# A change to a kernel

A Trainium2 kernel in raw Bass. Each change is traced through the code before it is run; then its result is given, and at the end why.

## The inputs

From the reference program:

~~~python
kernel_name = 'mk_gps_d4_gnn_r32_4ba3d9'
~~~

The reference program's inputs, by name, type and shape:

~~~text
x: float32 [3125, 256]
src: int32 [50000]
dst: int32 [50000]
edge_attr_128: float32 [50000, 128]
edge_type_2: int32 [50000]
L0_gnn_W1: float32 [256, 256]
L0_gnn_att_src1: float32 [4, 64]
L0_gnn_att_dst1: float32 [4, 64]
L0_gnn_b1: float32 [256]
L0_gnn_W2: float32 [256, 256]
L0_gnn_att_src2: float32 [4, 64]
L0_gnn_att_dst2: float32 [4, 64]
L0_gnn_b2: float32 [256]
L0_mix_Wq: float32 [256, 256]
L0_mix_bq: float32 [256]
L0_mix_Wk: float32 [256, 256]
L0_mix_bk: float32 [256]
L0_mix_Wv: float32 [256, 256]
L0_mix_bv: float32 [256]
L0_mix_Wfc: float32 [256, 256]
L0_mix_bfc: float32 [256]
L0_ffn_gate_w: float32 [256, 8]
L0_ffn_gate_b: float32 [8]
L0_ffn_W1: float32 [8, 256, 512]
L0_ffn_b1: float32 [8, 512]
L0_ffn_W2: float32 [8, 512, 256]
L0_ffn_b2: float32 [8, 256]
L1_gnn_W1: float32 [256, 256]
L1_gnn_W2: float32 [256, 256]
L1_mix_w_qkv: float32 [256, 768]
L1_mix_b_qkv: float32 [768]
L1_mix_kln_g: float32 [32]
L1_mix_kln_b: float32 [32]
L1_mix_vln_g: float32 [32]
L1_mix_vln_b: float32 [32]
L1_mix_w1: float32 [256, 256]
L1_mix_b1: float32 [256]
L1_mix_w2: float32 [256, 256]
L1_mix_b2: float32 [256]
L1_ffn_gate_w: float32 [256, 8]
L1_ffn_gate_b: float32 [8]
L1_ffn_w1: float32 [8, 256, 1024]
L1_ffn_b1: float32 [8, 1024]
L1_ffn_w2: float32 [8, 1024, 256]
L1_ffn_b2: float32 [8, 256]
L2_gnn_Wn: float32 [256, 256]
L2_gnn_bn: float32 [256]
L2_gnn_We: float32 [256, 128]
L2_gnn_be: float32 [256]
L2_gnn_attn: float32 [1, 1, 256]
L2_mix_W_qkv: float32 [256, 384]
L2_mix_W_out: float32 [128, 256]
L2_mix_b_out: float32 [256]
L2_ffn_gate_w: float32 [256, 16]
L2_ffn_gate_b: float32 [16]
L2_ffn_w1: float32 [16, 256, 512]
L2_ffn_b1: float32 [16, 512]
L2_ffn_w2: float32 [16, 512, 256]
L2_ffn_b2: float32 [16, 256]
L2_ffn_gamma: float32 [256]
L2_ffn_beta: float32 [256]
L3_gnn_Wk: float32 [2, 256, 256]
L3_gnn_Wq: float32 [2, 256, 256]
L3_gnn_Wv: float32 [2, 256, 256]
L3_gnn_Wa: float32 [2, 256, 256]
L3_gnn_Watt: float32 [2, 32, 2, 8, 8]
L3_gnn_Wmsg: float32 [2, 32, 2, 8, 8]
L3_gnn_pri: float32 [2, 32, 2]
L3_gnn_skip: float32 [2]
L3_mix_w_qkv: float32 [1536, 256]
L3_mix_w_out: float32 [256, 512]
L3_mix_b_out: float32 [256]
L3_ffn_router_w: float32 [8, 256]
L3_ffn_w1: float32 [8, 256, 256]
L3_ffn_b1: float32 [8, 256]
L3_ffn_w2: float32 [8, 256, 256]
L3_ffn_b2: float32 [8, 256]
~~~

## The kernel

This version passes the check below. Parts that the changes do not touch are left out, as marked.

~~~python
from contextlib import ExitStack
import concourse.bass as bass
from concourse import mybir
F32 = mybir.dt.float32
BF16 = mybir.dt.bfloat16
I32 = mybir.dt.int32
U32 = mybir.dt.uint32
ALU = mybir.AluOpType
ACT = mybir.ActivationFunctionType
AX = mybir.AxisListType
N, D, E = 3125, 256, 50000
P = 125
# ... lines 13 to 15 left out
TE = 416
# ... lines 17 to 29 left out
def later(i, n=2):
    return not isinstance(i, int) or i >= n
def piped(eng, count, stages, unroll=4):
    first = -(-(max(lag for lag, _ in stages) + unroll) // unroll) * unroll
    def step(i, u):
        for lag, body in stages:
            if not isinstance(i, int) or 0 <= i - lag < count:
                body(i - lag, (u - lag) % unroll)
    for i in range(first):
        step(i, i % unroll)
    last = count // unroll * unroll
    with eng.Fori(first // unroll, last // unroll) as k:
        for u in range(unroll):
            step(unroll * k + u, u)
    for i in range(last, count + max(lag for lag, _ in stages)):
        step(i, i % unroll)
class Core:
# ... lines 47 to 49 left out
    def dram(self, name, shape, dt=F32):
        return self.nc.dram_tensor(name, shape, dt, kind="Internal").ap()
class Phase:
    def __init__(self, core, name):
        self.core, self.nc, self.name = core, core.nc, name
# ... lines 55 to 76 left out
    core.ident = keep.sb("ident", [128, 128])
    core.ones = keep.sb("ones", [128, 128])
    core.tri = keep.sb("tri", [128, 128])
    core.low = keep.sb("low", [128, 128])
    core.iota = keep.sb("iota", [128, 128])
    core.iotap = keep.sb("iotap", [128, 1])
    core.minusp = keep.sb("minusp", [128, 1])
# ... lines 84 to 99 left out
def sort_edges(core, keep):
    ins = core.ins
    core.e_src = keep.sb("e_src", [128, TE], I32)
    core.e_srct = keep.sb("e_srct", [128, TE], I32)
    core.e_row = keep.sb("e_row", [128, TE])
    core.e_minusrow = keep.sb("e_minusrow", [128, TE])
    core.e_loc = keep.sb("e_loc", [128, TE])
    core.e_first = keep.sb("e_first", [128, TE])
    core.t_dst = keep.sb("t_dst", [104, 4])
    core.t_open = keep.sb("t_open", [104, 4])
    core.e_ee = keep.sb("e_ee", [128, TE])
    core.e_blk = keep.sb("e_blk", [1, TE], I32)
    core.locrow = core.dram("locrow", (TE * 128,))
    core.locrow16 = core.dram("locrow16", (TE * 128,), BF16)
    core.resets = core.dram("resets", (2, TE, 128))
    core.chain = core.dram("chain", (3, 2 * TE))
# ... lines 116 to 122 left out
    with Phase(core, "prep") as keep2:
        dstc = keep2.sb("dst", [P, ER])
        hic = keep2.sb("hi", [P, ER])
        loc = keep2.sb("lo", [P, ER])
# ... lines 127 to 141 left out
        with Phase(core, "digits") as ph:
# ... lines 143 to 193 left out
            def _(act):
                for i in range(2):
                    act.wait_ge(turned, i + 1)
                    act.copy(rowsb[:, i, :, :], pt[:, :, :]).then_inc(rows_out, 1)
# ... lines 198 to 219 left out
        with Phase(core, "count") as ph:
# ... lines 221 to 223 left out
            total = ph.sb("total", [P, NT])
# ... lines 225 to 237 left out
            def _(pe):
# ... lines 239 to 249 left out
                pe.matmul(ph_b[:, :], core.tri[0:P, 0:P], total[:, :], start=True, stop=True)
                pe.matmul(ph_c[:, :], core.ones[0:P, 0:P], total[:, :], start=True, stop=True).then_inc(ranked, 1)
            @block.vector
            def _(v):
# ... lines 254 to 264 left out
                v.tensor_copy(total[:, :], ph_t[:, :]).then_inc(copied, 1)
# ... lines 266 to 276 left out
        with Phase(core, "place") as ph:
# ... lines 278 to 286 left out
            stage = ph.sb("stage", [P, 4, G, 4], I32)
# ... lines 288 to 300 left out
            def _(sp):
                def load(g, b):
                    if later(g):
# ... lines 304 to 309 left out
            def _(pe):
# ... lines 311 to 321 left out
                piped(pe, NGU, [(0, count), (1, look)])
            @block.vector
            def _(v):
# ... lines 325 to 328 left out
                def hots(g, b):
                    v.wait_ge(rows_in[b % 2], 32 * (g // 2 + 1) if isinstance(g, int) else 16 * (g - b % 2 + 2))
                    if later(g, 4):
# ... lines 332 to 346 left out
                def run_on(j):
                    def body(g, b):
# ... lines 349 to 352 left out
                        if j or later(g, 1):
# ... lines 354 to 358 left out
                def score(g, b):
                    v.wait_ge(attr_in[b % 2], 16 * (g // 2 + 1) if isinstance(g, int) else 8 * (g - b % 2 + 2))
# ... lines 361 to 367 left out
                def place(g, b):
# ... lines 369 to 375 left out
                    if later(g, 4):
                        v.wait_ge(scat[b], G * 16 * (g // 4) if isinstance(g, int) else G * 4 * (g - b))
                    v.tensor_copy(pos[:, b, :], posf2[:, :])
                    v.tensor_copy(stage[:, b, :, 0:3], rec[:, bass.ds(g * G, G), 0:3])
                    v.tensor_scalar(stage[:, b, :, 3].bitcast(F32), ee[:, b, :], wea[:, 128:129], None, ALU.add)
                    v.drain()
                    v.sem_inc(placed, 1)
                piped(v, NGU, [(0, hots), (1, score), (2, place)] + [s for j in range(G) for s in (same(j), run_on(j))] + [(0, ranks)])
# ... lines 384 to 391 left out
            def _(gp):
                gp.iota(io[:, :], [[1, TE]], 0, 0, allow_small_or_imprecise_dtypes=True).then_inc(counted, 1)
                def scatter(g, b):
                    gp.wait_ge(placed, g + 1)
                    gp.nop(nofuse=True)
                    for j in range(G):
                        gp.indirect_dma_start(recs, bass.IndirectOffsetOnAxis(ap=pos[:, b, j:j + 1].bitcast(U32), axis=0),
                                              stage[:, b, j, :], None).then_inc(scat[b], 16)
# ... lines 400 to 402 left out
    with Phase(core, "cols") as ph:
        R, J = 104, 4
# ... lines 405 to 533 left out
def edge_pass(core, name, kind, H, CT, acc, refs, crow, table, idx, look=None):
    nc = core.nc
    NCH, R, HT = TE // CT, CT * H, CT // 2
    NB = 8 if kind == "ee" else 4
    NM = 2 if kind == "hgt" else 4
    W = table.shape[1]
    F = D if kind == "hgt" else 0
    X = F + D
    WO = D + H + (H if kind == "gat" else 0)
    QT = 1 if kind == "ee" else CT // 4
    LT = BF16 if kind == "gat" else F32
    with Phase(core, name) as ph:
        ix = ph.sb("ix", [128, 2 * NB, CT], I32)
        g = ph.sb("g", [128, NB, CT, max(F + WO, W)])
        here = ph.sb("here", [128, 2, CT, P + 1])
        stage = ph.sb("stage", [P + 1, 2, CT, WO])
# ... lines 550 to 558 left out
        if kind != "ee":
            hot = ph.sb("hot", [128, 2, CT * 128], LT)
            found = ph.psum("found", [128, 2, 512])
        if kind == "gat":
# ... lines 563 to 565 left out
        if kind == "ee":
            ex = ph.sb("ex", [128, 2, CT])
        s_ix, s_parts = ph.sem("ix"), ph.sem("parts")
        s_g = [ph.sem(f"g{b}") for b in range(NB)]
        s_loc = [ph.sem(f"loc{b}") for b in range(2)]
        s_mask = [ph.sem(f"mask{b}") for b in range(NM)]
        s_kept = [ph.sem(f"kept{b}") for b in range(4)]
        s_hot, s_found, s_prod, s_raw, s_rows, s_top, s_back, s_x, s_ex, s_msg, s_here, s_out, s_staged, s_added = (
            ph.sem(n) for n in ("hot", "found", "prod", "raw", "rows", "top", "back", "x", "ex", "msg", "here", "out", "staged", "added"))
        block = ph.block()
        def every(k, b, n, per):
            return per * (k // n + 1) if isinstance(k, int) else per // n * (k - b % n + n)
        @block.gpsimd
        def _(gp):
            def indices(k, b):
                gp.tensor_copy(ix[:, b, :], idx[:, bass.ds(k * CT, CT)]).then_inc(s_ix, 1)
            def gather(k, b):
                if later(k, NB):
                    gp.wait_ge(s_out, CT * (k - NB + 1))
                gp.wait_ge(s_ix, k + 1)
                gp.nop(nofuse=True)
                for j in range(CT):
                    gp.indirect_dma_start(g[:, b % NB, j, 0:W], None, table,
                                          bass.IndirectOffsetOnAxis(ap=ix[:, b, j:j + 1].bitcast(U32), axis=0)).then_inc(s_g[b % NB], 16)
            piped(gp, NCH, [(0, indices), (1, gather)], 2 * NB)
        @block.sync
        def _(sp):
            def load_masks(k, b):
                if later(k, NM):
                    sp.wait_ge(s_top, k - NM + 1)
                    sp.nop(nofuse=True)
                for i in range(2):
                    sp.dma_start(masks[:, b % NM, i, :], core.resets[i, bass.ds(k * CT, CT), :].unsqueeze(1).to_broadcast([CT, H, 128])
                                 ).then_inc(s_mask[b % NM], 16)
            def load_locs(k, b):
                if later(k):
                    sp.wait_ge(s_found, k - 1)
                    sp.nop(nofuse=True)
                sp.dma_start(hot[:, b % 2, :], (core.locrow16 if kind == "gat" else core.locrow)[bass.ds(k * CT * 128, CT * 128)].partition_broadcast(128)).then_inc(s_loc[b % 2], 16)
            def keep(h):
                def body(k, b):
                    sp.wait_ge(s_staged, CT * k + HT * (h + 1))
                    sp.dma_start(crow[bass.ds(k * CT + h * HT, HT), :].unsqueeze(0), stage[P:P + 1, b % 2, h * HT:h * HT + HT, 0:D + H]).then_inc(s_kept[h + 2 * (b % 2)], 16)
                return body
            if kind == "hgt":
                piped(sp, NCH, [(0, load_locs), (0, load_masks), (3, keep(0)), (3, keep(1))])
            else:
                piped(sp, NCH, [(0, load_masks)] + ([(1, load_locs)] if kind == "gat" else []) + [(4, keep(0)), (4, keep(1))])
            for q in range(4):
                sp.wait_ge(s_kept[q], 8 * NCH)
        @block.tensor
        def _(pe):
            def find(k, b):
                pe.wait_ge(s_hot, k + 1)
                if isinstance(k, int) and k == 0:
                    pe.wait_ge(s_parts, 1)
                if later(k):
                    pe.wait_ge(s_raw, k - 1)
                for j in range(CT):
                    if j % 4 == 0:
                        blks = blocks_of(core, mybir.EngineType.PE, k * CT + j, 4)
                    mm = pe.matmul(found[:, b % 2, j * 3 * H:(j + 1) * 3 * H], hot[0:P, b % 2, 128 * j:128 * j + 128],
                                   parts[:, bass.ds(blks[j % 4], 1), :, :].rearrange("p o h s -> p (o h s)"), start=True, stop=True)
                mm.then_inc(s_found, 1)
            asked = [None] * CT
            def whose(k, b):
                asked[:] = blocks_of(core, mybir.EngineType.PE, k * CT, CT)
            def queries(k, b):
                blks = list(asked)
                pe.wait_ge(s_hot, k + 1)
                if later(k, 1):
                    pe.wait_ge(s_prod, k)
                for h in range(2):
                    for j in range(HT):
                        mm = pe.matmul(found[:, h, j * D:j * D + D], hot[0:P, b % 2, 128 * (h * HT + j):128 * (h * HT + j) + 128],
                                       look[:, bass.ds(blks[h * HT + j], 1), :].rearrange("p o c -> p (o c)"), start=True, stop=True)
                mm.then_inc(s_found, 1)
            def turn(k, b):
                pe.wait_ge(s_raw, k + 1)
                if later(k, 1):
                    pe.wait_ge(s_top, k)
                pe.transpose(rows[:, 0:128], raw[:, b % 2, :, :].rearrange("p t h -> p (t h)"), core.ident[:, :]).then_inc(s_rows, 1)
            def turn_back(k, b):
                pe.wait_ge(s_top, k + 1)
                if later(k, 1):
                    pe.wait_ge(s_x, k)
                pe.nop(nofuse=True)
                pe.transpose(back[:, 0:R], top[:, b % 2, :], core.ident[0:R, 0:R]).then_inc(s_back, 1)
            def total(h):
                def body(k, b):
                    if h == 0:
                        pe.wait_ge(s_here, QT * (k + 1))
                        if kind != "ee":
# ... lines 659 to 671 stand in the diff
        def _(act):
            def one_hot(k, b):
                act.wait_ge(s_loc[b % 2], every(k, b, 2, 16))
                act.activation(hot[:, b % 2, :], hot[:, b % 2, :], ACT.Abs, bias=core.minusp[:, 0:1])
                act.drain()
                act.activation(hot[:, b % 2, :], hot[:, b % 2, :], ACT.Relu, bias=core.ones[:, 0:1], scale=-1.0).then_inc(s_hot, 1)
            def rows_here(k, b):
                if later(k):
                    act.wait_ge(s_out, CT * (k - 1))
                for t in range(CT):
                    act.activation(here[:, b % 2, t, :], core.iota[:, 0:P + 1], ACT.Abs, bias=core.e_minusrow[:, bass.ds(k * CT + t, 1)])
                act.drain()
                act.activation(here[:, b % 2, :, :], here[:, b % 2, :, :], ACT.Relu, bias=core.ones[:, 0:1], scale=-1.0).then_inc(s_here, 1)
            def exponent(k, b):
                act.wait_ge(s_x, k + 1)
                to = ex[:, b % 2, :].unsqueeze(2) if kind == "ee" else g[:, b, :, X:X + H]
                act.activation(to, x[:, b % 2, :, :], ACT.Exp).then_inc(s_ex, 1)
            def take(h):
# ... lines 690 to 699 stand in the diff
            elif kind == "hgt":
                piped(act, NCH, [(3, take(0)), (3, take(1)), (2, exponent), (0, one_hot), (1, rows_here)], NB)
            else:
                piped(act, NCH, [(1, take(0)), (0, exponent), (1, take(1))], NB)
        @block.vector
        def _(v):
            if kind == "gat":
                v.tensor_copy(parts[:, :, :, 0], look)
                v.drain()
                v.tensor_tensor(left[:, 0, :, :], look, parts[:, :, :, 0], ALU.subtract)
                v.drain()
                v.tensor_copy(parts[:, :, :, 1], left[:, 0, :, :])
                v.drain()
                v.tensor_tensor(left[:, 1, :, :], left[:, 0, :, :], parts[:, :, :, 1], ALU.subtract)
                v.drain()
                v.tensor_copy(parts[:, :, :, 2], left[:, 1, :, :]).then_inc(s_parts, 1)
            v.memset(acc[:, :, 0:WO], 0.0)
            v.drain()
            def score(k, b):
                v.wait_ge(s_g[b], every(k, b, NB, 16 * CT))
                if later(k):
                    v.wait_ge(s_back, k - 1)
                    v.wait_ge(s_x, k - 1)
                r = raw[:, b % 2, :, :]
                if kind == "gat":
                    v.wait_ge(s_found, k + 1)
                    v.tensor_reduce(sums[:, :, :], found[:, b % 2, 0:3 * R].rearrange("p (t h s) -> p t h s", h=H, s=3), AX.X, ALU.add)
                    v.drain()
                    v.tensor_tensor(sums[:, :, :], sums[:, :, :], g[:, b, :, D:D + H], ALU.add)
                    v.drain()
                    v.scalar_tensor_tensor(out=r, in0=sums[:, :, :], scalar=0.2, in1=sums[:, :, :], op0=ALU.mult, op1=ALU.max).then_inc(s_raw, 1)
                elif kind == "ee":
                    e = g[:, b, :, D + 1:D + 2]
                    v.tensor_tensor(e, e, core.e_ee[:, bass.ds(k * CT, CT)].unsqueeze(2), ALU.add)
                    v.drain()
                    v.scalar_tensor_tensor(out=r, in0=e, scalar=0.01, in1=e, op0=ALU.mult, op1=ALU.max).then_inc(s_raw, 1)
                else:
                    v.wait_ge(s_found, k + 1)
                    kw = g[:, b, :, 0:D]
                    v.tensor_tensor(kw, kw, found[:, :, :].rearrange("p h (t c) -> p (h t) c", c=D), ALU.mult).then_inc(s_prod, 1)
                    v.drain()
                    v.tensor_reduce(r, g[:, b, :, 0:D].rearrange("p t (h d) -> p t h d", h=H), AX.X, ALU.add).then_inc(s_raw, 1)
            def scan(k, b):
                v.wait_ge(s_rows, k + 1)
                v.wait_ge(s_mask[b % NM], every(k, b, NM, 32))
                if later(k):
                    v.wait_ge(s_back, k - 1)
                v.tensor_tensor_scan(fwd[:, :], masks[:, b % NM, 0, :], rows[:, 0:128], -BIG, ALU.add, ALU.max)
            def scan_back(k, b):
                v.drain()
                v.tensor_tensor_scan(top[:, b % 2, ::-1], masks[:, b % NM, 1, ::-1], fwd[:, ::-1], -BIG, ALU.add, ALU.max).then_inc(s_top, 1)
            def edges_here(q):
                def body(k, b):
                    if q == 0 and later(k):
                        v.wait_ge(s_out, CT * (k - 1))
                    v.tensor_tensor(here[:, b % 2, 4 * q:4 * q + 4, :], core.iota[:, 0:P + 1].unsqueeze(1).to_broadcast([128, 4, P + 1]),
                                    core.e_row[:, bass.ds(k * CT + 4 * q, 4)].unsqueeze(2).to_broadcast([128, 4, P + 1]), ALU.is_equal
                                    ).then_inc(s_here, 1)
                return body
            def weighed_here(q):
                def body(k, b):
                    if q == 0:
                        v.wait_ge(s_ex, k + 1)
                        if later(k):
                            v.wait_ge(s_out, CT * (k - 1))
                    for t in (2 * q, 2 * q + 1):
                        ins = v.tensor_scalar(here[:, b % 2, t, :], core.iota[:, 0:P + 1], core.e_row[:, bass.ds(k * CT + t, 1)], ex[:, b % 2, t:t + 1],
                                              ALU.is_equal, ALU.mult)
                    if q == 3:
                        ins.then_inc(s_here, 1)
                return body
            def less(k, b):
                v.wait_ge(s_back, k + 1)
                if later(k):
                    v.wait_ge(s_ex, k - 1)
                if kind == "gat":
                    v.tensor_tensor(g[:, b, :, D + H:WO], backv, core.e_first[:, bass.ds(k * CT, CT)].unsqueeze(2).to_broadcast([128, CT, H]), ALU.mult)
                v.tensor_tensor(x[:, b % 2, :, :], raw[:, b % 2, :, :], backv, ALU.subtract).then_inc(s_x, 1)
                v.tensor_copy(refs[:, :, bass.ds(k, 1)].rearrange("r s o -> r (s o)"), top[:, b % 2, 0:128:127])
            def weigh(q):
                def body(k, b):
                    if q == 0:
                        v.wait_ge(s_ex, k + 1)
                    m = g[:, b, 4 * q:4 * q + 4, F:X].rearrange("p g (h d) -> p g h d", h=H)
                    v.tensor_tensor(m, m, g[:, b, 4 * q:4 * q + 4, X:X + H].unsqueeze(3).to_broadcast([128, 4, H, D // H]), ALU.mult).then_inc(s_msg, 1)
                return body
            blks = [None] * CT
            def add(t):
                def body(k, b):
                    n = HT if kind != "hgt" else CT
                    if t % n == 0:
                        blks[t:t + n] = blocks_of(core, mybir.EngineType.DVE, k * CT + t, n)
                    v.wait_ge(s_staged, CT * k + t + 1)
# ... lines 793 to 799 stand in the diff
                piped(v, NCH, [now(score), add(4), now(scan), add(5), now(scan_back), add(6), now(edges_here(0)), add(7), now(edges_here(1)),
                               add(0), now(less), add(1), now(weigh(0)), add(2), now(weigh(1)), add(3)], NB)
            elif kind == "ee":
                piped(v, NCH, [now(score), add(4), now(scan), add(5), now(scan_back), add(6), now(less), add(7), now(weighed_here(0)), add(0),
                               now(weighed_here(1)), add(1), now(weighed_here(2)), add(2), now(weighed_here(3)), add(3)], NB)
            else:
                piped(v, NCH, [now(score), add(0), now(scan), add(1), now(scan_back), add(2), now(less), add(3), now(weigh(0))], NB)
def edge_join(core, name, H, CT, acc, refs, crow, tops):
    NCH, R, J = TE // CT, CT * H, 4
    WA = D + 2 * H
    WC = WA + (H + 1 if tops else 0)
    with Phase(core, name) as ph:
        rule = ph.sb("rule", [H, 3, 2 * TE])
        vals = ph.sb("vals", [H, 2 * TE])
        fwd = ph.sb("fwd", [H, 2 * TE])
        ref = ph.sb("ref", [H, 2 * TE + 1])
        fac = ph.sb("fac", [H, 2 * TE + 1])
        part = ph.sb("part", [104, J, WC])
        at = ph.sb("at", [104, NT, J])
        hot = ph.sb("hot", [104, 2, J, P])
        off = ph.sb("off", [104, NT])
        keep = ph.sb("keep", [P, 2])
        p_sel = ph.psum("p_sel", [H, 2, 512])
        p_fac = ph.psum("p_fac", [104, 3, J, H])
        p_out = ph.psum("p_out", [P, 2, 512])
        loaded, parts_in, sel, scaled, fac_ready, turned, hot_s, out_s, joined = (
            ph.sem(n) for n in ("loaded", "parts_in", "sel", "scaled", "fac_ready", "turned", "hot", "outs", "joined"))
        block = ph.block()
        @block.sync
        def _(sp):
            for i in range(3):
                sp.dma_start(rule[:, i, :], core.chain[i, :].partition_broadcast(H)).then_inc(loaded, 16)
            for j in range(J):
                sp.dma_start(part[:, j, 0:D + H], crow[104 * j:104 * j + 104, :]).then_inc(parts_in, 16)
        @block.tensor
        def _(pe):
            for s in range(2):
                for j in range(CT):
                    mm = pe.matmul(p_sel[:, s, j * NCH:j * NCH + NCH], core.ident[0:R, j * H:j * H + H], refs[:, s, :], start=True, stop=True)
            mm.then_inc(sel, 1)
            pe.wait_ge(fac_ready, 1)
            for i, (m, o) in enumerate(((fac, 1), (fac, 0)) + (((ref, 0),) if tops else ())):
                for j in range(J):
                    mm = pe.matmul(p_fac[:, i, j, :], m[:, 208 * j + o:208 * j + o + 207:2], core.ident[0:H, 0:H], start=True, stop=True)
            mm.then_inc(turned, 1)
            for t in range(NT):
                pe.wait_ge(hot_s, t + 1)
                if t >= 2:
                    pe.wait_ge(joined, t - 1)
                for j in range(J):
                    mm = pe.matmul(p_out[:, t % 2, 0:WC], hot[:, t % 2, j, :], part[:, j, :], start=(j == 0), stop=(j == J - 1))
                mm.then_inc(out_s, 1)
        @block.scalar
        def _(act):
            act.wait_ge(scaled, 1)
            act.activation(fac[:, 1:], fwd[:, :], ACT.Exp).then_inc(fac_ready, 1)
        @block.vector
        def _(v):
            v.memset(fac[:, 0:1], 0.0)
            v.memset(ref[:, 0:1], 0.0)
            v.tensor_scalar(off[:, :], core.iota[0:104, 0:NT], -float(P), None, ALU.mult)
            v.drain()
            v.tensor_tensor(at[:, :, :], core.t_dst[:, :].unsqueeze(1).to_broadcast([104, NT, J]), off[:, :].unsqueeze(2).to_broadcast([104, NT, J]), ALU.add)
            v.wait_ge(loaded, 48)
            v.wait_ge(sel, 1)
            for s in range(2):
                def woven(a):
                    return a.rearrange("h (k j s) -> h s j k", j=CT, s=2)[:, s, :, :]
                v.tensor_tensor(woven(vals[:, :]), p_sel[:, s, 0:TE].rearrange("h (j k) -> h j k", j=CT), woven(rule[:, 2, :]), ALU.add)
            v.drain()
            v.tensor_tensor_scan(fwd[:, :], rule[:, 0, :], vals[:, :], -BIG, ALU.add, ALU.max)
            v.drain()
            v.tensor_tensor_scan(ref[:, 2 * TE:0:-1], rule[:, 1, ::-1], fwd[:, ::-1], -BIG, ALU.add, ALU.max)
            v.drain()
            v.tensor_tensor(fwd[:, :], vals[:, :], ref[:, 1:], ALU.subtract)
            v.drain()
            v.sem_inc(scaled, 1)
            v.wait_ge(turned, 1)
            v.wait_ge(parts_in, 64)
            for j in range(J):
# ... lines 880 to 941 left out
def normalize(core, name, src, dst, G=1, gain=None):
# ... lines 943 to 1004 left out
def project(core, name, src, w, M, use, bias=None, table=None):
    mode, dst = use
    cuts = [(c, min(c + 512, M)) for c in range(0, M, 512)]
    with Phase(core, name) as ph:
# ... lines 1009 to 1019 left out
        def _(pe):
            def turn(t, b):
                pe.wait_ge(s_rows, t + 1)
                if later(t):
# ... lines 1024 to 1027 left out
            def multiply(t, b):
                pe.wait_ge(s_xt, t + 1)
                if later(t):
# ... lines 1031 to 1035 left out
            piped(pe, NT, [(0, turn), (2, multiply)])
        @block.scalar
        def _(act):
            def lay(t, b):
                act.wait_ge(s_turn, t + 1)
                if later(t, 4):
                    act.wait_ge(s_mm, t - 3)
                act.copy(xt[:, b, :, :], ptv[:, b % 2, :, :]).then_inc(s_xt, 1)
            each(act, NT, lay, 4, peel=True)
        @block.vector
        def _(v):
            def stage(t, b):
                if later(t, 4):
# ... lines 1049 to 1053 left out
            def take(t, b):
                v.wait_ge(s_mm, t + 1)
                if mode == "pass" and later(t, 4):
                    v.wait_ge(s_stored[b], 4 * (t - b) if not isinstance(t, int) else 16 * (t // 4))
                if mode == "copy" and bias is None:
# ... lines 1059 to 1073 left out
            piped(v, NT, [(0, stage), (3, take)])
# ... lines 1075 to 1133 left out
def gat(core, name, g, th, brow):
    H, CT = 4, 8
# ... lines 1136 to 1183 left out
def gram(core, name, kv, K, left, right, out, sums=None):
    C = K // 128
    W = kv.shape[2]
    with Phase(core, name) as ph:
# ... lines 1188 to 1193 left out
        def _(pe):
            def product(t, b):
                pe.wait_ge(s_st, t + 1)
                first, end = isinstance(t, int) and t == 0, isinstance(t, int) and t == NT - 1
# ... lines 1198 to 1206 left out
        def _(v):
            def take(t, b):
                if later(t, 4):
# ... lines 1210 to 1217 left out
def normed_gram(core, name, src, w, K, W, g):
    C, G, Y = K // 128, 2 * K // W, 6
    cuts = [(c, c + 512) for c in range(0, 2 * K, 512)]
    with Phase(core, name) as ph:
# ... lines 1222 to 1230 left out
        s_w, s_turn, s_xt, s_mm, s_y, s_sq, s_ve, s_sd, s_ln, s_gram = (
            ph.sem(n) for n in ("w", "turn", "xt", "mm", "y", "sq", "ve", "sd", "ln", "gram"))
# ... lines 1233 to 1262 left out
        def _(act):
            for i in range(NT + 3):
                t = i
                if t < NT:
# ... lines 1267 to 1269 left out
                    act.copy(xt[:, t % 2, :, :].rearrange("p k c -> p (k c)"), pt[:, t % 2, 0:2 * P]).then_inc(s_xt, 1)
                t = i - 1
                if 0 <= t < NT:
# ... lines 1273 to 1275 left out
                    for n, (c, d) in enumerate(cuts):
                        act.copy(y[:, t % Y, c:d], kv[:, t % 2, n, :])
# ... lines 1278 to 1382 left out
def linear_mix(core, hold, name, src, K, W, scale, kv_w, q_t, out_w, kv_b=None, q_b=None, out_b=None, prepare=None, sums=False, normed=False):
    C = K // 128
    a, cvec = hold
    with Phase(core, f"{name}_kvs") as pk:
# ... lines 1387 to 1408 left out
        else:
            with Phase(core, f"{name}_kv") as pv:
                kv = pv.sb("kv", [P, NT, 2 * K])
                with Phase(core, f"{name}_w") as pw:
                    w = weights(core, pw, "w", 2 * K, kv_w)
                    b = rowvec(core, pw, "b", 2 * K, *kv_b, parts=P) if kv_b is not None else None
                    project(core, f"{name}_project", src, w, 2 * K, ("copy", kv), bias=b)
# ... lines 1416 to 1441 left out
def renew(core, name, x, xn, mix=None, part=None, fetch=None, norm=True, onward=None, keep=None, out=None):
# ... lines 1443 to 1456 left out
    TOP = fetch["TOP"] if fetch else 0
    NB = 8
    with Phase(core, name) as ph:
# ... lines 1460 to 1464 left out
        s_turn, s_xt, s_mm, s_take, s_out = (ph.sem(n) for n in ("turn", "xt", "mm", "take", "out"))
# ... lines 1466 to 1480 left out
        if fetch:
            y = ph.sb("y", [P, NB, TOP, D])
            s_in = [ph.sem(f"in{b}") for b in range(NB)]
# ... lines 1484 to 1497 left out
        def _(sp):
# ... lines 1499 to 1504 left out
            for i in range(NT + 5):
# ... lines 1506 to 1510 left out
                if t < NT and out is not None:
                    sp.wait_ge(s_x, t + 1)
                    sp.dma_start(out[P * t:P * t + P, :], x[:, t, :]).then_inc(s_out, 16)
# ... lines 1514 to 1525 left out
            if out is not None:
                sp.wait_ge(s_out, 16 * NT)
        if fetch:
            @block.gpsimd
            def _(gp):
                for t in range(NT):
                    if t >= NB:
                        gp.wait_ge(s_x, t - NB + 1)
                    for k in range(TOP):
                        gp.indirect_dma_start(y[:, t % NB, k, :], None, fetch["ty"],
                                              bass.IndirectOffsetOnAxis(ap=fetch["pos"][:, t, k:k + 1].bitcast(U32), axis=0)).then_inc(s_in[t % NB], 16)
# ... lines 1537 to 1579 left out
        def _(act):
            if norm:
                act.wait_ge(s_eps, 1)
            for i in range(NT + 6):
                t = i
                if mix and t < NT:
# ... lines 1586 to 1588 left out
                    act.copy(xt0[:, t % 2, :, :].rearrange("p k c -> p (k c)"), pt0[:, t % B0, 0:2 * P]).then_inc(s_xt0, 1)
# ... lines 1590 to 1597 left out
                if wide and 0 <= t < NT:
# ... lines 1599 to 1601 left out
                    act.copy(xt_of(t).rearrange("p k c -> p (k c)"), pt1[:, t % 2, 0:2 * P]).then_inc(s_xt, 1)
                t = i - 6
                if passing > 512 and t >= 0:
# ... lines 1605 to 1607 left out
                    act.copy(rows[:, t % 4, 512:passing], out1[:, t % B1, 1, 0:passing - 512]).then_inc(s_half, 1)
        @block.vector
        def _(v):
# ... lines 1611 to 1620 left out
            def fetched(t):
                v.wait_ge(s_in[t % NB], 16 * TOP * (t // NB + 1))
                y0 = y[:, t % NB, 0, :]
# ... lines 1624 to 1631 left out
                if TOP == 2:
                    to = y0 if gain is not None or fetch.get("plus") else x[:, t, :]
                    ins = v.scalar_tensor_tensor(out=to, in0=y[:, t % NB, 1, :], scalar=fetch["w8"][:, t, 1:2], in1=to, op0=ALU.mult, op1=ALU.add)
# ... lines 1635 to 1652 left out
            def scaled(t):
                y0 = y[:, t % NB, 0, :]
# ... lines 1655 to 1730 left out
def moe(core, name, settle, fetch, TOP, NE, F, gate_w, gate_b, w1, b1, w2, b2, func, weigh, capacity=None):
# ... lines 1732 to 1736 left out
    with Phase(core, name) as ph:
# ... lines 1738 to 1742 left out
        with Phase(core, f"{name}_route") as pr:
# ... lines 1744 to 1749 left out
            before = pr.sb("before", [P, NT + 1, NE])
# ... lines 1751 to 1761 left out
            lo = pr.sb("lo", [P, NT, TOP])
# ... lines 1763 to 1826 left out
            with Phase(core, f"{name}_rank") as pk:
# ... lines 1828 to 1842 left out
                def _(v):
# ... lines 1844 to 1873 left out
                    v.tensor_scalar(lo[:, :, :], hi[:, :, :], ROUND, -ROUND, ALU.add, ALU.add)
                    v.drain()
                    v.tensor_copy(hi[:, :, :], lo[:, :, :])
                    v.drain()
                    v.scalar_tensor_tensor(out=lo[:, :, :], in0=hi[:, :, :], scalar=-128.0, in1=posf[:, :, :], op0=ALU.mult, op1=ALU.add)
# ... lines 1879 to 1886 left out
            with Phase(core, f"{name}_invert") as pk:
# ... lines 1888 to 1905 left out
                def _(v):
# ... lines 1907 to 1911 left out
                    for q in range(NQ):
                        at = lo[:, q * TQ:(q + 1) * TQ, :].rearrange("p t k -> p (t k)")
# ... lines 1914 to 1926 left out
        with Phase(core, f"{name}_experts") as pe_:
# ... lines 1928 to 1938 left out
            s_turn, s_xt, s_up, s_ht, s_down, s_y = (pe_.sem("turn"), pe_.sem("xt"), pe_.sem("up"),
# ... lines 1940 to 1946 left out
            def _(sp):
                def load(t, b):
                    if later(t, 4):
# ... lines 1950 to 1955 left out
            def w_in(eng, t, b):
                eng.wait_ge(s_w[b], 48 * (t // 4 + 1) if isinstance(t, int) else 12 * (t - b + 4))
            @block.gpsimd
            def _(gp):
                def gather(t, b):
                    if later(t, 4):
# ... lines 1962 to 1968 left out
            def _(pe):
                def turn(t, b):
                    pe.wait_ge(s_x[b], 16 * (t // 4 + 1) if isinstance(t, int) else 4 * (t - b + 4))
                    if later(t):
# ... lines 1973 to 1976 left out
                def up(t, b):
                    w_in(pe, t, b)
                    pe.wait_ge(s_xt, t + 1)
                    if later(t):
# ... lines 1981 to 1986 left out
                def down(t, b):
                    pe.wait_ge(s_ht, t + 1)
                    if later(t):
# ... lines 1990 to 1993 left out
                piped(pe, TT, [(0, turn), (1, up), (2, down)])
            @block.vector
            def _(v):
                def lay(t, b):
                    v.wait_ge(s_turn, t + 1)
                    if later(t):
                        v.wait_ge(s_up, t - 1)
                    v.tensor_copy(xt[:, b % 2, :, :].rearrange("p k c -> p (k c)"), px[:, b % 2, 0:256]).then_inc(s_xt, 1)
                def result(t, b):
                    v.wait_ge(s_down, t + 1)
                    if later(t, 4):
                        v.wait_ge(s_o[b], 4 * (t - b) if not isinstance(t, int) else 16 * (t // 4))
# ... lines 2006 to 2009 left out
                piped(v, TT, [(0, lay), (2, result)])
            @block.scalar
            def _(act):
                act.dma_start(b2s[:, :, :].rearrange("p e c -> p (e c)"), b2.rearrange("e c -> (e c)").partition_broadcast(128)).then_inc(s_b2, 16)
                def middle(t, b):
                    act.wait_ge(s_up, t + 1)
                    w_in(act, t, b)
                    if later(t):
# ... lines 2018 to 2025 left out
                piped(act, TT, [(0, middle), (2, put)])
# ... lines 2027 to 2035 left out
def layer0(core, hold, x, xn, s_first):
    ins = core.ins
    with Phase(core, "l0") as ph:
# ... lines 2039 to 2069 left out
        project(core, "l0_gat2_h", g, w[1], D + 8, ("copy", g), table=th)
# ... lines 2071 to 2110 left out
def layer1(core, x, xn, o):
# ... lines 2112 to 2114 left out
    with Phase(core, "l1_edges") as pe_:
# ... lines 2116 to 2131 left out
        s_ix, s_here, s_out, s_added = (pe_.sem(n) for n in ("ix_ready", "here", "out", "added"))
# ... lines 2133 to 2143 left out
        def _(gp):
            def indices(i, b):
                if later(i, RB):
                    gp.wait_ge(s_out, EG * (i - RB + 1))
# ... lines 2148 to 2154 left out
            piped(gp, NG, [(1, gather), (0, indices)], 8)
        @block.tensor
        def _(pe):
            for i in range(NG + 2):
                if i < NG:
                    pe.wait_ge(s_here, i + 1)
                    pe.wait_ge(s_g[i % RB], 16 * EG * (i // RB + 1))
                    for j in range(EG):
                        if i:
                            pe.wait_ge(s_added, EG * (i - 1) + j + 1)
                        pe.matmul(out[:, j, 0:D], here[:, i % 4, j, :], g[:, i % RB, j, :], start=True, stop=True).then_inc(s_out, 1)
# ... lines 2166 to 2235 left out
        def _(v):
            def edges_here(i):
                if i >= 4:
                    v.wait_ge(s_out, EG * (i - 3))
                v.tensor_tensor(here[:, i % 4, :, :], core.iota[:, 0:P].unsqueeze(1).to_broadcast([128, EG, P]),
                                core.e_loc[:, i * EG:i * EG + EG].unsqueeze(2).to_broadcast([128, EG, P]), ALU.is_equal).then_inc(s_here, 1)
            def add(i):
                blks = blocks_of(core, mybir.EngineType.DVE, i * EG, EG)
                for j in range(EG):
                    slot = acc[:, bass.ds(blks[j], 1), :].rearrange("p o c -> p (o c)")
                    v.wait_ge(s_out, EG * i + j + 1)
                    if i or j:
                        v.wait_ge(s_added, EG * i + j)
                    v.tensor_tensor(slot, slot, out[:, j, 0:D], ALU.add).then_inc(s_added, 1)
# ... lines 2250 to 2308 left out
            v.wait_ge(s_added, TE)
# ... lines 2310 to 2330 left out
def layer2(core, hold, x, xn, o):
    ins = core.ins
    acc, table = o["acc"], o["table"]
    CT = 8
# ... lines 2335 to 2358 left out
def open_layer3(core, hold):
# ... lines 2360 to 2364 left out
    with Phase(core, "l3_mats") as pm:
# ... lines 2366 to 2390 left out
        with Phase(core, "l3_prod") as p3:
# ... lines 2392 to 2426 left out
            def _(act):
                for n in range(1, 8, 2):
                    act.wait_ge(s_mm, n + 1)
                    act.copy(w[n // 4][:, n // 2 % 2, 512 * (n % 2):512 * (n % 2) + 512], acc[:, n, :])
# ... lines 2431 to 2433 left out
def hgt(core, name, l, x, xn, o):
    H, CT = 32, 4
    table, crow = o["table"][l], core.dram(f"{name}_crow", (TE, D + H))
    with Phase(core, name) as ph:
# ... lines 2438 to 2440 left out
        edge_pass(core, f"{name}_ep", "hgt", H, CT, acc, refs, crow, table.rearrange("n (t c) -> (n t) c", t=2), core.e_srct, look=o["q"])
# ... lines 2442 to 2446 left out
def layer3(core, hold, x, xn, o):
    ins = core.ins
    for l in range(2):
        hgt(core, f"l3_hgt{l}", l, x, xn, o)
# ... lines 2451 to 2458 left out
    core = Core(nc, ins, out)
# ... lines 2460 to 2517 left out
def lay_out(i):
# ... lines 2519 to 2534 left out
    put["L1_mix_kv_b"], put["L1_mix_q_b"] = b[256:].copy(), b[:256].copy()
# ... lines 2536 to 2553 left out
def kernel(**inputs):
# ... lines 2555 to 2558 left out
    for name, a in lay_out(inputs).items():
        arrays[f"in_{name}"] = a
        ins[name] = nc.dram_tensor(f"in_{name}", a.shape, mybir.dt.from_np(a.dtype), kind="ExternalInput").ap()
    out = nc.dram_tensor("out", (N, D), F32, kind="ExternalOutput").ap()
    build(nc, ins, out)
    return _run(nc, [arrays], core_ids=[0]).results[0]["out"]
~~~

## The check

Each version is built for the chip and then run in the instruction-level simulator with its race detector on. The run must end, and the outputs must be finite and agree with the reference within bounds. A version can fail by a data race, a semaphore race, a deadlock, NaN or inf, wrong values, a read of memory that it has not written, or a refusal by the build. The simulator fills memory that was never written with NaN and refuses most reads of bytes that still belong to an earlier tile. The race detector takes semaphore waits and drains, with what follows from them, as order. Queue order serves between TensorE's matmuls and transposes, except in the row-tile case below; on another engine it does not order a compute instruction's write after an earlier compute instruction's read, whatever the distance. It also counts as data races, when nothing orders them, two engines on one PSUM bank and 32-partition quadrant, reads included; two matmuls from different row tiles of one tiling mode into one bank and quadrant; and two Pool instructions in which different Q7 cores both read or both write the same 16 partitions, the cores being counted from each operand's start partition. A wait on an engine's compute instruction covers its earlier compute instructions. Most reads of SBUF or PSUM bytes last written under another tensor's name are refused, padding included.

## Change 1, to the kernel above

~~~diff
--- before.py
+++ after.py
@@ -659,13 +659,13 @@
                             pe.wait_ge(s_msg, QT * (k + 1))
                     for t in range(h * HT, h * HT + HT):
                         if later(k, 1) or t >= 4:
-                            pe.wait_ge(s_staged, CT * k + t - 3)
+                            pe.wait_ge(s_staged if kind == "hgt" else s_added, CT * k + t - 3)
                         pe.matmul(out[:, t % 4, 0:WO], here[:, b % 2, t, :], g[:, b, t, F:F + WO], start=True, stop=True).then_inc(s_out, 1)
                 return body
             if kind == "ee":
-                piped(pe, NCH, [(0, turn), (1, total(0)), (0, turn_back), (1, total(1))], NB)
+                piped(pe, NCH, [(0, turn), (0, turn_back), (1, total(0)), (1, total(1))], NB)
             elif kind == "gat":
-                piped(pe, NCH, [(1, turn), (2, total(0)), (1, turn_back), (2, total(1)), (0, find)], NB)
+                piped(pe, NCH, [(1, turn), (2, total(0)), (1, turn_back), (0, find), (2, total(1))], NB)
             else:
                 piped(pe, NCH, [(2, total(0)), (0, whose), (1, turn), (2, total(1)), (1, turn_back), (0, queries)], NB)
         @block.scalar
@@ -690,10 +690,12 @@
                 def body(k, b):
                     if later(k):
                         act.wait_ge(s_kept[h + 2 * (b % 2)], every(k, b, 2, 16) - 16 if isinstance(k, int) else 8 * (k - b % 2))
-                        act.wait_ge(s_added, CT * (k - 2) + HT * (h + 1))
+                        if kind == "hgt":
+                            act.wait_ge(s_added, CT * (k - 2) + HT * (h + 1))
+                    lo = 0 if kind == "hgt" else 96
                     for t in range(h * HT, h * HT + HT):
                         act.wait_ge(s_out, CT * k + t + 1)
-                        act.copy(stage[:, b % 2, t, :], out[:, t % 4, 0:WO]).then_inc(s_staged, 1)
+                        act.copy(stage[lo:P + 1, b % 2, t, :], out[lo:P + 1, t % 4, 0:WO]).then_inc(s_staged, 1)
                 return body
             if kind == "gat":
                 piped(act, NCH, [(3, take(0)), (2, exponent), (3, take(1)), (0, one_hot)], NB)
@@ -793,7 +795,7 @@
                     if t or later(k, 1):
                         v.wait_ge(s_added, CT * k + t)
                     slot = acc[:, bass.ds(blks[t], 1), 0:WO].rearrange("p o c -> p (o c)")
-                    v.tensor_tensor(slot, slot, stage[0:P, b % 2, t, :], ALU.add).then_inc(s_added, 1)
+                    v.tensor_tensor(slot, slot, stage[0:P, b % 2, t, :] if kind == "hgt" else out[0:P, t % 4, 0:WO], ALU.add).then_inc(s_added, 1)
                 return (2 if t >= HT and kind != "hgt" else 1), body
             now = lambda body: (0, body)
             if kind == "gat":
~~~

### Trace

1. The hunks in diff order.
 - `total(h)` on TensorE: the wait that frees bank `out[:, t % 4]` becomes `s_added` for "ee" and "gat". "hgt" keeps `s_staged`.
 - "ee" TensorE order: `turn_back` moves ahead of `total(0)`.
 - "gat" TensorE order: `find` moves ahead of `total(1)`.
 - `take(h)` on ScalarE: the `s_added` wait stays for "hgt" only. The copy covers partitions `96:126` of `out` and `stage` in the other kinds.
 - `add(t)` on VectorE: the second input becomes `out[0:P, t % 4, 0:WO]` for "ee" and "gat". The output `acc` and its increment are unchanged.

2. Bank release. "ee" and "gat" have CT=8, HT=4. Number the edge tiles n = 8k+t. Matmul n writes bank n%4, whose previous user is n-4. The wait is `CT * k + t - 3` = n-3. `s_added` reaches n-3 when adds 0..n-4 are complete.
 - k=0, t=4: waits for 1, so add 0 is complete.
 - k=10, t=0: waits for 77, so add 76 (chunk 9, t=4) is complete. Bank 0 held 76.
 - k=51, t=7: n=415 waits for 412, so add 411 is complete.
 - k=0, t<4 has no wait, and the banks are fresh.

 The count is exact. `s_added` has one incrementer, VectorE, and every add waits for the previous count, so no other increment can meet the wait.

3. Does the release cover the ScalarE read of the same bank? `add` executes `v.wait_ge(s_staged, CT * k + t + 1)` before its tensor_tensor, and ScalarE increments `s_staged` on the copy of tile n. TensorE waits for the add, the add waited for the copy, and the copy waited for `s_out` n+1. Both readers precede the next write, and the matmul precedes both readers.

4. Can ScalarE and VectorE meet on one bank and quadrant? Both read partitions 96..124 of `out`, which is quadrant 3. The Trainium skill's PSUM page counts read against read as a collision. For tile n, VectorE reads after ScalarE's copy has completed. ScalarE can next be reading n+1..n+3, in the other banks. It can touch n+4 only after `s_out` n+5, and matmul n+4 waits for add n. This needs one bank per `t % 4`. The allocation is left out, but the earlier kernel lets TensorE write n+1 while ScalarE reads n, so a shared bank would already collide there. No conflict remains.

5. Operand legality. The add has `slot` in SBUF and one PSUM input, which is within the one-PSUM-tensor limit. Both are [125, WO] starting at partition 0. WO is 264 for "gat" and 257 for "ee", under 512 words. The copy starts at partition 96 and spans 30 partitions, inside quadrant 3. The matmul writes all P+1=126 rows, as `here` has P+1 columns, so rows 96..125 of `out` are written.

6. Are unwritten rows of `stage` read? Rows 0..95 are no longer written in "ee" and "gat". The readers are `keep`, which takes `stage[P:P + 1, ...]` = row 125 and columns 0:D+H, and `add`, which no longer reads `stage` there. Row 125 lies in 96..125. Closed.

7. The dropped `s_added` wait in `take`. It protected `stage[:, b % 2]` from VectorE's old read of chunk k-2. The remaining reader is the DMA in `keep`, and the `s_kept` wait stays: for k=2, h=0 it wants 16*2-16=16, the first completion of that slot. Did that wait also protect `ex` or `x`? `exponent(k)` waits for `s_x` k+1, from `less(k)`. In VectorE order that follows the weighed_here bodies of k-2, and a wait on an instruction covers the earlier ones. `hot` is reloaded only after `s_found` k-1. Neither leaned on the removed wait.

8. Deadlock in "ee". VectorE step i: score(i), add4(i-2), scan(i), add5(i-2), scan_back(i), add6(i-2), less(i), add7(i-2), weighed0(i), add0(i-1), and so on to add3(i-1). TensorE step j: turn(j), turn_back(j), total0(j-1), total1(j-1). ScalarE step i: take0(i-1), exponent(i), take1(i-1). Take i=j=11.
 - turn(11) needs score(11). turn_back(11) needs scan_back(11), behind add4(9) and add5(9). These need take1(9) in ScalarE step 10 and total1(9) in TensorE step 10, both earlier.
 - total0(10) at t=3 needs add7(9), behind less(11). less(11) needs turn_back(11), which now precedes total0(10). In the old order this would be a cycle; the move removes it.
 - weighed0(11) needs exponent(11), behind take0(10), hence total0(10), whose last need add7(9) stands before weighed0(11).
 - total1(10) at t=4..7 needs add0..add3(10), interleaved after weighed0..3(11). These need only exponent(11), the older output and take0(10). take1(10) follows exponent(11).

 First trip: total0(0) has no bank wait and needs weighed3(0), which is VectorE step 0. Last trip: chunk 51 has no later score; add4..7(51) fall in step 53, after total1(51), whose needs add0..3(51) are in step 52. It ends.

9. Deadlock in "gat". VectorE step i: score, add4(i-2), scan, add5, scan_back, add6, here0, add7(i-2), here1, add0(i-1), less(i), add1, weigh0(i), add2, weigh1(i), add3(i-1). TensorE step j: turn(j-1), total0(j-2), turn_back(j-1), find(j), total1(j-2). ScalarE: take0(i-3), exponent(i-2), take1(i-3), one_hot(i). TensorE step 12:
 - turn(11) needs score(11), which needs find(11) from step 11.
 - total0(10) needs add4..7(9). They lie before less(11) in VectorE step 11 and need scan(11), which has turn(11), and take1(9), which has total1(9) from TensorE step 11.
 - turn_back(11) needs scan_back(11), behind add5(9) only. Closed.
 - find(12) needs one_hot(12), at the end of ScalarE step 12 after take1(9). It also needs `load_locs(12)`, which waits for `s_found` 11. All are earlier.
 - total1(10) needs add0..3(10). add0(10) needs take0(10), first in ScalarE step 13, after one_hot(12), which does not depend on total1(10). add1(10) stands behind less(11), which has turn_back(11). add2(10) stands behind weigh0(11), which needs exponent(11), behind take0(10), all supplied. take1(10) follows exponent(11).

 The gather ring asks for output four chunks back, and `edges_here(0)` for k=11 asks `s_out` 80, chunks 0..9. total1(9) needs add3(9) of VectorE step 10, which is earlier. No cycle.

10. Does moving `find` open a hazard on `found`? It still waits for `s_raw` k-1, so score(k-2) has read slot b%2. In "ee", turn and turn_back become neighbours, on one row tile although the transpose back has K=R=8: both read from partition 0. turn_back waits for `s_top`, which VectorE raises after reading `rows`, so turn is complete.

11. "hgt" selects the old semaphore, the old wait, lo=0 and the old input. The sums are unchanged elsewhere: ScalarE's fp32 copy no longer stands between PSUM and the add, and the values are those of `out`.

12. Weighing. No fault was met. The riskiest new access is VectorE's direct read of `out[0:P, t % 4, 0:WO]` beside ScalarE's read and TensorE's rewrite. It is closed by `v.wait_ge(s_staged, CT * k + t + 1)` on one side and TensorE's `s_added` wait for CT*k+t-3 on the other. The new circular waits close through the moved `turn_back`. The forecast is a pass, with the unseen `out` and `rows`/`back` allocations as the residual doubt.

Verdict before the run: it passes the check (chance of passing: 91 in 100).

### Result

The version passed the check. It also gave the right result on a Trainium2 chip.

## Why change 1 passed

A near version failed with a data race:

~~~text
PsumBankConflict: PSUM bank conflict (core 0): Activation READ(l0_gat1_ep_out) and the earlier DVE READ(l0_gat1_ep_out) both use PSUM bank 0, partitions 96-127, and nothing orders them: the earlier instruction is DVE instruction #1775 and engine Activation is only synchronized with DVE instructions through #1770.
Prior Instruction I-5385 : DVE TensorTensor out=[dt.float32@l0_gat1_acc_set:R[DVE_tmp_5390][[6600, 125], [1, 264]]] in=[dt.float32@l0_gat1_acc_set:R[DVE_tmp_5390][[6600, 125], [1, 264]], dt.float32@l0_gat1_ep_out_set:[[2048, 125], [1, 264]]] op=AluOpType.add  update:S[l0_gat1_ep_added]++1
[cut]
~~~

From that version to this one (the hunks that bear on the fault; one other is left out):

~~~diff
--- before.py
+++ after.py
@@ -691,16 +689,12 @@
             def take(h):
                 def body(k, b):
-                    if kind != "hgt":
-                        if later(k):
-                            act.wait_ge(s_kept[h + 2 * (b % 2)], every(k, b, 2, 16) - 16 if isinstance(k, int) else 8 * (k - b % 2))
-                        act.wait_ge(s_out, CT * k + HT * (h + 1))
-                        act.copy(stage[96:P + 1, b % 2, h * HT:h * HT + HT, :], out[96:P + 1, :, 0:WO]).then_inc(s_staged, HT)
-                        return
                     if later(k):
                         act.wait_ge(s_kept[h + 2 * (b % 2)], every(k, b, 2, 16) - 16 if isinstance(k, int) else 8 * (k - b % 2))
-                        act.wait_ge(s_added, CT * (k - 2) + HT * (h + 1))
+                        if kind == "hgt":
+                            act.wait_ge(s_added, CT * (k - 2) + HT * (h + 1))
+                    lo = 0 if kind == "hgt" else 96
                     for t in range(h * HT, h * HT + HT):
                         act.wait_ge(s_out, CT * k + t + 1)
-                        act.copy(stage[:, b % 2, t, :], out[:, t % 4, 0:WO]).then_inc(s_staged, 1)
+                        act.copy(stage[lo:P + 1, b % 2, t, :], out[lo:P + 1, t % 4, 0:WO]).then_inc(s_staged, 1)
                 return body
             if kind == "gat":
@@ -798,5 +792,5 @@
                     if t % n == 0:
                         blks[t:t + n] = blocks_of(core, mybir.EngineType.DVE, k * CT + t, n)
-                    v.wait_ge(s_staged if kind == "hgt" else s_out, CT * k + t + 1)
+                    v.wait_ge(s_staged, CT * k + t + 1)
                     if t or later(k, 1):
                         v.wait_ge(s_added, CT * k + t)
~~~

The change makes VectorE read `out[0:P, t % 4, 0:WO]` directly while ScalarE still copies partitions 96..125 of the same bank. The Trainium skill's PSUM page counts two reads of one bank and quadrant as a collision, and the message shows the checker does too. Two lines keep this version right. `v.wait_ge(s_staged, CT * k + t + 1)` puts each add after ScalarE's copy of that tile. TensorE's wait for `s_added` at CT*k+t-3 keeps the bank's next matmul, and so ScalarE's next read, behind the add.

In the near version the add waited for `s_out`, and `take` copied all four banks after `s_out` reached CT*k+HT*(h+1). Both readers started from the matmul alone. Its message names this pair: a ScalarE read of `l0_gat1_ep_out` and an earlier VectorE read, instruction #1775, both on bank 0, partitions 96-127, with ScalarE synchronized only through #1770. The `s_staged` wait restores the order: with the per-tile copy alone, the add and the copy of a tile would still both start from `s_out`. The simulator run and the separate chip run both passed.

The trace in hindsight. The forecast was right. Steps 3 and 4 decided it: copy before add, add before the bank's next matmul. Step 9 is false in "behind add5(9) only": `add(4)` of chunk 9 stands ahead of `scan_back` of chunk 11 too, so two adds do. Both need take1(9), so the closure holds. Step 12's "The new circular waits close through the moved `turn_back`" is true of "ee" only: in "gat" `turn_back` keeps its place after `total(0)`, and `find` is what moved. Step 4's bank layout and step 10's `rows`/`back` rested on left-out lines. The message's partition step of 2048 fp32 words fits four banks for `out`. The pass shows no conflict over `rows` and `back` in the simulator.

To carry over. When a second engine starts reading a PSUM bank that another engine already reads, check that one read waits for the other, not merely that both wait for the matmul, and that the bank's next write waits for the later reader.
